# A change to a kernel

A Trainium2 kernel in raw Bass. Each change is traced through the code before it is run; then its result is given, and at the end why.

## The inputs

From the reference program:

~~~python
kernel_name = 'mk_conv_attn_hybrid_d4_conv_nchw128_r4_25f6aa'
~~~

The reference program's inputs, by name, type and shape:

~~~text
x: float32 [16, 32, 16, 16]
L0_conv_w_theta: float32 [4, 32]
L0_conv_w_phi: float32 [4, 32]
L0_conv_w_g: float32 [16, 32]
L0_conv_w_o: float32 [32, 16]
L0_conv_gamma: float32 [1]
L1_conv_gamma: float32 [32]
L1_conv_beta: float32 [32]
L1_conv_W_in: float32 [128, 32]
L1_conv_conv_w: float32 [64, 1, 4]
L1_conv_conv_b: float32 [64]
L1_conv_W_x: float32 [34, 64]
L1_conv_W_dt: float32 [64, 2]
L1_conv_b_dt: float32 [64]
L1_conv_A_log: float32 [64, 16]
L1_conv_D_skip: float32 [64]
L1_conv_W_out: float32 [32, 64]
L1_conv_W_p: float32 [32, 32]
L1_conv_b_p: float32 [32]
L1_conv_s1: float32 [1]
L1_conv_s2: float32 [1]
L2_attn_Wq: float32 [256, 32]
L2_attn_Wk: float32 [256, 32]
L2_attn_Wv: float32 [256, 32]
L2_attn_Wu: float32 [32, 256]
L2_attn_bu: float32 [32]
L2_ffn_router_w: float32 [32, 8]
L2_ffn_router_b: float32 [8]
L2_ffn_expert_w: float32 [8, 32, 32]
L2_ffn_expert_b: float32 [8, 32]
L3_attn_edge_index: int32 [2, 1048576]
L3_attn_edge_values: float32 [1048576]
L3_attn_positions: float32 [65536, 3]
L3_attn_qkv_w: float32 [32, 96]
L3_attn_qkv_b: float32 [96]
L3_attn_proj_w: float32 [32, 32]
L3_attn_proj_b: float32 [32]
L3_attn_gate_w: float32 [4, 1]
L3_attn_gate_b: float32 [4]
L3_ffn_ffn_w1: float32 [33, 19, 32, 128]
L3_ffn_ffn_b1: float32 [33, 19, 128]
L3_ffn_ffn_w2: float32 [33, 19, 128, 32]
L3_ffn_ffn_b2: float32 [33, 19, 32]
L3_ffn_wq: float32 [33, 19, 32, 32]
L3_ffn_wk: float32 [33, 19, 32, 32]
L3_ffn_wv: float32 [33, 19, 32, 32]
L3_ffn_wo: float32 [33, 19, 32, 32]
L3_ffn_attn_mask: bool [33, 19]
L3_ffn_ffn_mask: bool [33, 19]
~~~

## The kernel

This version passes the check below. Parts that the changes do not touch are left out, as marked.

~~~python
from contextlib import ExitStack
import concourse.bass as bass
from concourse import mybir
ALU = mybir.AluOpType
ACT = mybir.ActivationFunctionType
F32 = mybir.dt.float32
BF16 = mybir.dt.bfloat16
I32 = mybir.dt.int32
U32 = mybir.dt.uint32
U8 = mybir.dt.uint8
AX_X = mybir.AxisListType.X
P = 128
C = 32
G = P // C
J = 4
N = 256
NT = J * N
HALF = 512
B = G * J
def broadcast_rows(ap, rows):
    return bass.AP(ap.tensor, ap.offset, [[0, rows]] + [list(x) for x in ap.ap])
def hybrid_kernel(nc, a, out):
    with ExitStack() as ctx:
        def sb(name, shape, dt=F32):
            return ctx.enter_context(nc.sbuf_tensor(name, shape, dt))
        def sem(name):
            return ctx.enter_context(nc.semaphore(name))
        ps = ctx.enter_context(nc.psum_tensor("ps", [P, 8, HALF], F32))
        def bank(k, n=1):
            return ps[:, k:k + n, :].rearrange("p a b -> p (a b)")
# ... lines 31 to 38 left out
        X = sb("X", [P, NT])
# ... lines 40 to 64 left out
        S = 16
# ... lines 66 to 72 left out
        late = sb("late", [P, 32 * P])
# ... lines 74 to 76 left out
        work = sb("work", [P, 23 * NT])
        def area(at, n):
            return work[:, at * NT:(at + n) * NT]
# ... lines 80 to 121 left out
        older, upto, after = band[:, 0, :], band[:, 1, :], band[:, 2, :]
# ... lines 123 to 156 left out
        CHUNK = 16
        GW = CHUNK
        SYMBOL = 6
        SPACE = SYMBOL + 1
# ... lines 161 to 206 left out
        KN = C + 1
# ... lines 208 to 219 left out
        wgt = late[:, 0:BL * KN].rearrange("p (b k) -> p b k", k=KN)
        msk = late[:, 3 * P:3 * P + BL * KN].rearrange("p (b k) -> p b k", k=KN)
        gate3 = late[:, 6 * P:8 * P].rearrange("p (b k) -> p b k", k=C)
# ... lines 223 to 234 left out
        sm3 = sb("sm3", [P, 2, 32])
        NB, NOPS = a["L3_ffn_attn_mask"].shape
        STEPS = NB * NOPS
# ... lines 238 to 244 stand in the diff
        k4 = area(6, 1)
        v4 = area(7, 1)
        p4 = area(8, 1)[:, 0:HALF]
        pt4 = area(9, 1)[:, 0:HALF]
        y4 = area(10, 1)
        w4 = area(11, 1)[:, 0:4 * C].rearrange("p (k c) -> p k c", c=C)
        w1_4 = area(11, 1)[:, HALF:HALF + F]
        w2_4 = area(11, 1)[:, HALF + F:HALF + F + C]
        b1_4 = area(11, 1)[:, HALF + F + C:HALF + F + C + 1]
        b2_4 = area(11, 1)[:, HALF + F + C + 8:HALF + F + C + 9]
        h_t = area(12, 1)[0:C, 0:C]
# ... lines 256 to 279 stand in the diff
        step_chain = sem("step_chain")
        attn_chain = sem("attn_chain")
        ffn_pe = sem("ffn_pe")
        ffn_act = sem("ffn_act")
# ... lines 284 to 383 left out
        normed = sem("normed")
# ... lines 385 to 417 left out
        x_new = sem("x_new")
        stored = sem("stored")
# ... lines 420 to 451 left out
        def load_w2():
# ... lines 453 to 456 left out
            for g in range(G):
# ... lines 458 to 460 left out
                yield rb_row[0:1, g, :], a["L2_ffn_router_b"].rearrange("(o e) -> o e", o=1)
        def load_experts():
            for g in range(G):
                yield e_bd[C * g:C * g + C, g, :].rearrange("p (e c) -> p e c", e=E2), \
                    a["L2_ffn_expert_w"].rearrange("e d c -> d e c")
                yield eb_bd[E2 * g:E2 * g + E2, C * g:C * g + C], a["L2_ffn_expert_b"]
        n_ex = 16 * len(list(load_experts()))
        def load_w3():
# ... lines 469 to 471 left out
            for g in range(G):
                r = slice(C * g, C * g + C)
                yield w_q3[r, r], qkv[:, 0:C]
                yield w_k3[r, r], qkv[:, C:2 * C]
                yield w_p3[r, r], a["L3_attn_proj_w"]
                yield b_q3[r, :], col(qkv_b)[0:C, :]
                yield b_k3[r, :], col(qkv_b)[C:2 * C, :]
                yield b_p3[r, :], col(a["L3_attn_proj_b"])
                for h in range(H3):
                    c = slice(2 * C + hd * h, 2 * C + hd * h + hd)
                    yield w_v3[r, h, hd * h:hd * h + hd], qkv[:, c]
                h, c = g, slice(2 * C + hd * g, 2 * C + hd * g + hd)
                yield b_v3[C * h + hd * h:C * h + hd * h + hd, :], col(qkv_b)[c, :]
                yield gate_w3[r, :], broadcast_rows(a["L3_attn_gate_w"][h, :], C)
                yield gate_b3[r, :], broadcast_rows(a["L3_attn_gate_b"][h:h + 1], C)
        n_w3 = 16 * len(list(load_w3()))
        n_w2 = 16 * len(list(load_w2()))
# ... lines 489 to 512 stand in the diff
        def chained(eng, chain):
            count = [0]
            def link(ins):
                count[0] += 1
                ins.then_inc(chain, 1)
                eng.wait_ge(chain, count[0])
            return link
        def weigh_planes(eng, k, q):
            r = slice(CHUNK * q, CHUNK * (q + 1))
            return eng.tensor_tensor(plane_hot[k],
                                     col_hot[:, r, :].unsqueeze(2).to_broadcast([P, CHUNK, PLANES, C]),
                                     weighed[:, r, :].unsqueeze(3).to_broadcast([P, CHUNK, PLANES, C]),
# ... lines 525 to 531 left out
        def _(sp):
            sp.dma_start(X[:, :].rearrange("p (j n) -> p j n", j=J),
# ... lines 534 to 563 left out
            for i in range(J * S):
# ... lines 565 to 567 left out
                for v in range(2):
                    sp.dma_start(b_buf[i % 4][64 * v:64 * v + 64, :],
                                 broadcast_rows(b_dram[j, S * v + n, :], 64)).then_inc(b_in[i % 4], 16)
# ... lines 571 to 573 left out
            for k, name in enumerate(("attn_mask", "ffn_mask")):
                sp.dma_start(steps_u8[:, k * STEPS:(k + 1) * STEPS],
                             a["L3_ffn_" + name].rearrange("(o b) n -> o (b n)", o=1)).then_inc(dma_m, 16)
            active = sp.alloc_register("sp_active")
            hold(sp, ctrl_ready, 1)
            sp.reg_load(active, ctrl[0:1, 0:1])
            with sp.Fori(0, ROUNDS) as outer:
                with sp.If_ne(active, 0):
# ... lines 582 to 590 stand in the diff
                                        sp.dma_start(dst, src).then_inc(dma_fa, 16)
# ... lines 592 to 606 stand in the diff
            link = chained(pool, pool_chain)
            nc.gpsimd.memset(nat0[:, :, :], 0.0).then_inc(filled, 1)
            nc.gpsimd.memset(wo_nat[:, :], 0.0).then_inc(filled, 1)
            nc.gpsimd.iota(seg_place[:, :], pattern=[[8192, SEG]], base=1, channel_multiplier=0,
                           allow_small_or_imprecise_dtypes=True).then_inc(place_sb, 1)
            link(nc.gpsimd.memset(ident[:, :], 0.0))
            link(nc.gpsimd.affine_select(out=ident[:, :], in_=ident[:, :], compare_op=ALU.not_equal,
                                         fill=1.0, base=0, pattern=[[-1, P]], channel_multiplier=1))
            link(nc.gpsimd.memset(averager[:, :], 0.0))
# ... lines 616 to 626 stand in the diff
                                allow_small_or_imprecise_dtypes=True))
            ones = sum(1 << SYMBOL * k for k in range(PLANES - 1))
            for k, width in ((0, EF), (1, GW)):
                for g in range(G):
                    nc.gpsimd.memset(g_base[:, k, g:g + 1], float(C * width * g + 1 - ones))
            for g in range(G):
                r = slice(C * g, C * g + C)
                link(nc.gpsimd.iota(weight[r, :], pattern=[[0, 1]], base=127 + 2 - 16 * SPACE,
                                    channel_multiplier=SPACE))
                for k, width in ((0, EF), (1, GW)):
                    link(nc.gpsimd.iota(p_base[r, k:k + 1], pattern=[[0, 1]], base=0,
                                        channel_multiplier=width))
# ... lines 639 to 650 left out
            for h in range(G):
                r = slice(C * h, C * h + C)
                link(nc.gpsimd.affine_select(out=diag[r, :], in_=diag[r, :], compare_op=ALU.not_equal,
                                             fill=1.0, base=0, pattern=[[-1, C]], channel_multiplier=1))
# ... lines 655 to 670 left out
            nc.gpsimd.tensor_copy(pick_state[:, :, :, :],
                                  diag[0:BC, :].rearrange("p (v n) -> p n v", v=2).unsqueeze(3)
                                  .to_broadcast([BC, S, 2, 64])).then_inc(w_rows_sb, 1)
# ... lines 674 to 689 left out
            for g in range(G):
                r = slice(C * g, C * g + C)
                link(nc.gpsimd.affine_select(out=head_scale[r, :], in_=head_scale[r, :],
                                             compare_op=ALU.is_ge, fill=0.0, base=0,
                                             pattern=[[-8, H3]], channel_multiplier=1))
                link(nc.gpsimd.affine_select(out=head_scale[r, :], in_=head_scale[r, :],
                                             compare_op=ALU.is_ge, fill=0.0, base=7,
                                             pattern=[[8, H3]], channel_multiplier=-1))
# ... lines 698 to 700 left out
            nc.gpsimd.iota(rank[:, :], pattern=[[-1, E2]], base=E2, channel_multiplier=0,
                           allow_small_or_imprecise_dtypes=True).then_inc(filled, 1)
# ... lines 703 to 707 left out
            def gather(i, done=gathered):
                nc.gpsimd.indirect_dma_start(
                    out=hit[:, i // C, 0, i % C:i % C + 1], out_offset=None,
                    in_=a["L3_attn_edge_values"].rearrange("(e o) -> e o", o=1),
                    in_offset=bass.IndirectOffsetOnAxis(ap=tab_i[:, i:i + 1], axis=0)).then_inc(done, 16)
# ... lines 713 to 727 left out
            pool.wait_ge(x_new, 2 * 2)
# ... lines 729 to 733 left out
            with pool.If(more > 0):
                pool.wait_ge(gathered, 16 * 2 * C)
                with pool.Fori(0, EDGES // (P * GW)) as t:
# ... lines 737 to 741 left out
                    pool.sem_inc(loop_passed, 1)
# ... lines 743 to 752 left out
            def window_bands(u):
# ... lines 754 to 758 left out
                nc.gpsimd.tensor_tensor(dst[:, :, :, 0, :], src,
                                        upto.unsqueeze(1).unsqueeze(1).to_broadcast([P, 2, WT, C]), ALU.mult)
                nc.gpsimd.tensor_tensor(dst[:, :, 0:WT - 1, 1, :], src[:, :, 1:, :],
                                        after.unsqueeze(1).unsqueeze(1).to_broadcast([P, 2, WT - 1, C]),
# ... lines 763 to 776 left out
            for h in range(H3):
                for k, dst in ((0, wgt), (1, msk)):
                    nc.gpsimd.dma_start(dst[C * h:C * h + C, :, 0:C],
# ... lines 780 to 785 stand in the diff
            act.wait_ge(proj0, 1)
            nc.scalar.activation(theta, bank(0, 2), ACT.Copy).then_inc(theta_sb, 1)
            act.wait_ge(vb_ps, 1)
# ... lines 789 to 794 left out
            def link(ins):
                n_act[0] += 1
                ins.then_inc(act_chain, 1)
                act.wait_ge(act_chain, n_act[0])
            def inverse_root(dst, src, eps):
                link(nc.scalar.activation(dst, src, ACT.Ln, bias=eps[:, :]))
# ... lines 801 to 838 left out
            for j in range(J):
# ... lines 840 to 843 left out
                nc.scalar.activation(dtu[:, r], pre, ACT.Relu, bias=b_dt[:, :]).then_inc(dt_parts, 1)
            act.wait_ge(dt_parts, J)
            link(nc.scalar.activation(dt_act, dt_act, ACT.Exp, scale=-1.0))
            for j in range(J):
                r = slice(j * NT, (j + 1) * NT)
                nc.scalar.activation(dt_act[:, r], dt_act[:, r], ACT.Ln, bias=1.0).then_inc(dt_log, 1)
# ... lines 850 to 906 left out
            for h in range(H3):
                last = nc.scalar.activation(q3[:, :, h, :], bank(4, 2).rearrange("p (s q) -> p s q", q=C),
                                            ACT.Identity, bias=b_qh[:, h:h + 1],
                                            scale=head_scale[:, h:h + 1])
            last.then_inc(q3_sb, 1)
            for jp in range(2):
                act.wait_ge(v3_ps, jp + 1)
                nc.scalar.activation(v3[jp].rearrange("p (g n) -> p g n", g=G),
                                     bank(4 * jp, 4).rearrange("p (g n) -> p g n", g=G),
                                     ACT.Identity, bias=b_v3[:, :]).then_inc(v3_sb, 1)
            for jp in range(2):
                for j in (2 * jp, 2 * jp + 1):
                    act.wait_ge(s3_shift, j + 1)
                    nc.scalar.activation(s3[j % 2], s3[j % 2], ACT.Exp).then_inc(s3_exp, 1)
                for j in (2 * jp, 2 * jp + 1):
                    act.wait_ge(o3_ps, j + 1)
# ... lines 923 to 928 stand in the diff
            with act.Fori(0, ROUNDS) as outer:
                with act.If_ne(active, 0):
# ... lines 931 to 938 stand in the diff
                                hold(act, attn_pe, ATTN_PE * i + 2)
                                nc.scalar.activation(v4.rearrange("p (g t) -> p g t", g=G), ps[:, 4:8, 0:N],
                                                     ACT.Copy).then_inc(attn_act, 1)
                                for b in range(B):
                                    hold(act, attn_dve, ATTN_DVE * i + 2 + 3 * b)
                                    for h in range(2):
                                        last = nc.scalar.activation(p4[:, h * N:(h + 1) * N],
                                                                    bank(0)[:, h * N:(h + 1) * N], ACT.Exp,
                                                                    bias=nm4[:, h:h + 1], scale=float(C) ** -0.5,
                                                                    accum_out=sm4[:, h:h + 1])
                                    last.then_inc(attn_act, 1)
                                hold(act, attn_pe, ATTN_PE * i + 2 + 3 * B)
                                nc.scalar.activation(y4, bank(2, 2), ACT.Copy).then_inc(attn_act, 1)
# ... lines 952 to 964 stand in the diff
        def _(dve):
            link = chained(dve, dve_chain)
            V = nc.vector
            EH = HALF
            def edges(first, end):
                for piece in range(first, end):
# ... lines 971 to 973 left out
                    at = slice(part * EH, (part + 1) * EH)
                    r_, c_ = e_row[:, c % 2, at], e_col[:, c % 2, at]
                    x_, u_, key = e_x[:, at], e_u[:, at], e_key[:, at]
                    link(V.tensor_tensor(x_, r_, c_, ALU.bitwise_xor))
                    V.scalar_tensor_tensor(u_, x_, 8.0, r_, ALU.mult, ALU.max)
                    V.scalar_tensor_tensor(key, r_, float(C), x_, ALU.mult, ALU.add).then_inc(e_used, 1)
# ... lines 980 to 983 left out
                    link(V.tensor_tensor(per(key), per(key),
                                         seg_place[:, :].unsqueeze(1).to_broadcast([P, EH // SEG, SEG]), ALU.add))
                    link(V.scalar_tensor_tensor(key, u_, float(N), key, ALU.is_lt, ALU.mult))
# ... lines 987 to 1023 left out
            for h in range(2):
                V.scalar_tensor_tensor(X[:, half(h)], bank(4 + h), gamma0[:, :], X[:, half(h)], ALU.mult,
                                       ALU.add).then_inc(x_new, 1)
            dve.wait_ge(x_new, 2)
# ... lines 1028 to 1039 left out
            def norm_half(k, h, dst):
                dve.wait_ge(rstd_sb, 2 * k - 1 + h)
                return V.tensor_tensor(dst[:, half(h)], bank(h), rstd[:, half(h)], ALU.mult)
# ... lines 1043 to 1051 left out
            for h in range(2):
                norm_half(1, h, xn).then_inc(x1_sb, 1)
# ... lines 1054 to 1094 left out
            def hot_rows(k, q):
                for s_ in range(CHUNK):
                    at = CHUNK * q + s_
# ... lines 1098 to 1201 left out
            for h in range(2):
                link(norm_half(2, h, xn))
                V.tensor_scalar(xn[:, half(h)], xn[:, half(h)], ln_g[:, :], ln_b[:, :], ALU.mult,
                                ALU.add).then_inc(normed, 1)
            for h in range(2):
                dve.wait_ge(wp_ps, h + 1)
                V.scalar_tensor_tensor(X[:, half(h)], bank(4 + h), b_p[:, :], X[:, half(h)], ALU.add,
                                       ALU.add).then_inc(x_new, 1)
            more = dve.value_load(over_i[0:1, 0:1], min_val=0, max_val=P)
            with dve.If(more > 0):
# ... lines 1212 to 1215 left out
                with dve.Fori(0, EDGES // (P * GW)) as t:
                    inside = [0]
                    def glink(ins):
# ... lines 1219 to 1221 left out
                        dve.sem_inc(loop_passed, 1)
# ... lines 1223 to 1243 left out
                    dve.sem_inc(gen_done, 1)
                    assert inside[0] == GEN, inside[0]
                table_indices(flink).then_inc(tab_dve, 1)
            def norm(k):
                for h in range(2):
                    norm_half(k, h, xn).then_inc(normed, 1)
            dve.wait_ge(filled, FILLED["alone"])
            for h in range(2):
                dve.wait_ge(rstd_sb, 2 * 3 - 1 + h)
                V.tensor_tensor(xpad[:, 2 * h:2 * h + 2, C:], bank(h).rearrange("p (j t) -> p j t", t=N),
                                rstd[:, half(h)].rearrange("p (j t) -> p j t", t=N), ALU.mult).then_inc(normed, 1)
# ... lines 1255 to 1292 left out
            for h in range(2):
                V.scalar_tensor_tensor(X[:, half(h)], bank(6 + h), b_u[:, :], X[:, half(h)], ALU.add,
                                       ALU.add).then_inc(x_new, 1)
# ... lines 1296 to 1339 left out
            for t in range(TT):
# ... lines 1341 to 1346 left out
                V.tensor_tensor(mix[t % 2].rearrange("p (e g c) -> p g e c", e=E2, g=G),
                                bank(4 + 2 * (t % 2), 2).rearrange("p (g e c) -> p g e c", g=G, c=C),
                                w.to_broadcast([P, G, E2, C]), ALU.mult).then_inc(ex_sb, 1)
            dve.wait_ge(y2_part, TT)
            for h in range(2):
                V.tensor_tensor(X[:, half(h)], X[:, half(h)], bank(2 + h), ALU.add).then_inc(x_new, 1)
# ... lines 1353 to 1366 left out
            def block_scores(j):
# ... lines 1368 to 1374 left out
                link(V.tensor_reduce(mx3[:, k, :], keys, AX_X, ALU.max))
                V.tensor_tensor(keys, keys, mx3[:, k, :].unsqueeze(2).to_broadcast([P, G * BL, KN]),
                                ALU.subtract).then_inc(s3_shift, 1)
            def block_probs(j):
# ... lines 1379 to 1382 left out
                link(V.tensor_reduce(sm3[:, k, :], keys, AX_X, ALU.add))
# ... lines 1384 to 1386 left out
                link(V.tensor_tensor(a_, keys[:, :, 0:C], mx3[:, k, :].unsqueeze(2)
                                     .to_broadcast([P, G * BL, C]), ALU.add))
                link(V.tensor_tensor(a_, a_, sm3[:, k, :].unsqueeze(2).to_broadcast([P, G * BL, C]), ALU.mult))
                four = a3[k].rearrange("p (b g k) -> p b g k", g=G, k=C)
                link(V.tensor_tensor(four, four, gate3[:, :, :].unsqueeze(2).to_broadcast([P, BL, G, C]),
# ... lines 1392 to 1398 left out
                for j in (2 * jp, 2 * jp + 1):
                    block_probs(j)
            dve.wait_ge(p3_ps, 1)
# ... lines 1402 to 1438 stand in the diff
                    ins.then_inc(chain, 1)
                    hold(dve, chain, base + done[0])
                return link_
            active = dve.alloc_register("dve_active")
            hold(dve, ctrl_ready, 1)
            dve.reg_load(active, ctrl[0:1, 0:1])
            with dve.Fori(0, ROUNDS) as outer:
                with dve.If_ne(active, 0):
# ... lines 1447 to 1454 stand in the diff
                                alink = counted(attn_chain, ATTN_LINKS * i, done)
                                hold(dve, attn_pe, ATTN_PE * i + 1)
                                V.tensor_copy(k4, bank(2, 2)).then_inc(attn_dve, 1)
                                for b in range(B):
                                    hold(dve, attn_pe, ATTN_PE * i + 3 + 3 * b)
                                    alink(V.tensor_reduce(mx4, bank(0).rearrange("p (h k) -> p h k", h=2), AX_X,
                                                          ALU.max))
                                    V.tensor_scalar(nm4, mx4, -float(C) ** -0.5, None, ALU.mult).then_inc(attn_dve, 1)
                                    hold(dve, attn_act, ATTN_ACT * i + 3 + b)
                                    alink(V.reciprocal(mx4, sm4))
                                    V.tensor_tensor(p4.rearrange("p (h k) -> p h k", h=2),
                                                    p4.rearrange("p (h k) -> p h k", h=2),
                                                    mx4.unsqueeze(2).to_broadcast([P, 2, N]),
                                                    ALU.mult).then_inc(attn_dve, 1)
                                    hold(dve, attn_pe, ATTN_PE * i + 4 + 3 * b)
                                    alink(V.tensor_copy(pt4, bank(1)))
                                    dve.sem_inc(attn_dve, 1)
                                hold(dve, attn_pe, ATTN_PE * i + 3 + 3 * B)
                                V.tensor_copy(h4, bank(0, 2)).then_inc(attn_dve, 1)
                                hold(dve, attn_dve, ATTN_DVE * i + 2 + 3 * B)
                                V.tensor_copy(mx4, nm4).then_inc(attn_chain, 1)
                                assert done[0] + 1 == ATTN_LINKS
# ... lines 1477 to 1496 stand in the diff
            def keep_warm(count, k):
                for _ in range(count):
                    T.matmul(bank(k), zero_bf[:, :], idle_bf[:, :], start=True, stop=True, skip_group_check=True)
# ... lines 1500 to 1506 left out
            for k in range(3):
                both_halves(2 * k, bd0[:, k, :], X).then_inc(proj0, 1)
# ... lines 1509 to 1527 left out
            for j in range(J):
                for h in range(2):
                    for q in range(2):
                        at = (2 * j + h) * N + q * P
# ... lines 1532 to 1697 left out
            for h in range(2):
                pe.wait_ge(normed, h + 1)
                one_half(4, bd0[:, 3, :], xn, h).then_inc(wp_ps, 1)
            def stream_norm(k, news, free):
                for h in range(2):
                    pe.wait_ge(x_new, 2 * news - 1 + h)
                    one_half(0, centerer[:, :], X, h).then_inc(centred, 1)
# ... lines 1705 to 1711 left out
            with pe.If(more > 0):
                pe.wait_ge(w2_sb, 1)
                with pe.Fori(0, EDGES // (P * GW)) as t:
                    pe.wait_ge(gen_slots, t + 1)
                    pe.sem_inc(loop_passed, 1)
# ... lines 1717 to 1723 left out
            pe.wait_ge(normed, 2 * 2)
# ... lines 1725 to 1797 left out
            pe.wait_ge(normed, 2 * 3)
# ... lines 1799 to 1836 left out
            pe.wait_ge(normed, 2 * 4)
# ... lines 1838 to 1848 left out
            def block_scores(j):
                k = j % 2
                for b in range(BL):
                    at = b % 2 * G * KN
# ... lines 1853 to 1883 left out
            def per_batch(k, weight, src):
                for g in range(G):
                    r = slice(C * g, C * g + C)
                    for h in range(2):
# ... lines 1888 to 1893 stand in the diff
            with pe.Fori(0, ROUNDS) as outer:
                with pe.If_ne(active, 0):
# ... lines 1896 to 1905 stand in the diff
                                    r = slice(C * g, C * g + C)
                                    for t in range(TT):
                                        last = T.matmul(bank(4 + g)[:, t * C:(t + 1) * C], h4[r, t * P:(t + 1) * P],
                                                        w4[r, 2, :], start=True, stop=True)
                                last.then_inc(attn_pe, 1)
                                hold(pe, attn_act, ATTN_ACT * i + 2)
                                hold(pe, attn_dve, ATTN_DVE * i + 1)
                                for b in range(B):
# ... lines 1914 to 1920 left out
                                    hold(pe, attn_dve, ATTN_DVE * i + 3 + 3 * b)
# ... lines 1922 to 1927 left out
                                    hold(pe, attn_dve, ATTN_DVE * i + 4 + 3 * b)
# ... lines 1929 to 1933 left out
                                    last.then_inc(attn_pe, 1)
                                hold(pe, attn_act, ATTN_ACT * i + 3 + B)
                                per_batch(0, w4[:, 3, :], y4).then_inc(attn_pe, 1)
# ... lines 1937 to 1958 stand in the diff
                            pe.reg_load(active, ctrl[0:1, 0:1])
_INS = [
    'x', 'L0_conv_w_theta', 'L0_conv_w_phi', 'L0_conv_w_g',
# ... lines 1962 to 1973 left out
def kernel(**inputs):
# ... lines 1975 to 1980 left out
    for name in _INS:
        a = _np.ascontiguousarray(inputs[name])
        arrays[f"in_{name}"] = a
        aps[name] = nc.dram_tensor(f"in_{name}", a.shape, _mybir.dt.from_np(a.dtype), kind="ExternalInput").ap()
# ... lines 1985 to 1988 left out
~~~

## The check

Each version is built for the chip and then run in the instruction-level simulator with its race detector on. The run must end, and the outputs must be finite and agree with the reference within bounds. A version can fail by a data race, a semaphore race, a deadlock, NaN or inf, wrong values, a read of memory that it has not written, or a refusal by the build. The simulator fills memory that was never written with NaN and refuses most reads of bytes that still belong to an earlier tile.

## Change 1, to the kernel above

~~~diff
--- before.py
+++ after.py
@@ -238,7 +238,6 @@
         F = a["L3_ffn_ffn_w1"].shape[-1]
         ROUNDS = 6
         assert ROUNDS * ROUNDS >= NB
-        NONE = 64
         h4 = area(0, 1)
         hid = area(1, 4)
         q4 = area(5, 1)
@@ -256,24 +255,28 @@
         mx4 = area(12, 1)[:, 64:66]
         nm4 = area(12, 1)[:, 72:74]
         sm4 = area(12, 1)[:, 80:82]
+        x_out = area(13, 1)
+        h_col = area(12, 1)[0:C, 128:128 + C]
+        per_op = lambda t: t.rearrange("p (b o) -> p b o", o=NOPS)
         steps_u8 = late[0:1, 1024:1024 + 320].bitcast(U8)[:, 0:2 * STEPS]
-        steps_f = late[0:1, 1408:1408 + 2 * STEPS].rearrange("p (t o) -> p t o", o=NOPS)
-        picked = late[0:1, 2688:2688 + 2 * STEPS].rearrange("p (t o) -> p t o", o=NOPS)
-        ops_at = sb("ops_at", [1, NB])
-        ops_back = sb("ops_back", [1, NB])
+        steps_f = late[0:1, 1408:1408 + 2 * STEPS]
+        picked = per_op(steps_f[:, 0:STEPS])
+        codes = per_op(late[0:1, 2688:2688 + STEPS])
+        codes_left = per_op(late[0:1, 3328:3328 + STEPS])
+        ops_at = sb("ops_at", [1, NOPS], U32)
+        code_base = per_op(area(12, 1)[0:1, 256:256 + STEPS])
+        code_top = sb("code_top", [1, NB])
         best8 = sb("best8", [1, 8])
         best8_i = sb("best8_i", [1, 8], U32)
-        op_f = sb("op_f", [1, 1])
-        one_hot = sb("one_hot", [1, NB])
-        flags = sb("flags", [1, 2, NB])
-        open_ = sb("open_", [1, NB])
-        from_block = sb("from_block", [1, 1])
-        found = sb("found", [1, 1])
-        next_block = sb("next_block", [1, 1])
-        ctrl_f = sb("ctrl_f", [1, 4])
-        ctrl = sb("ctrl", [1, 4], I32)
+        code8 = sb("code8", [1, 8])
+        one_hot = sb("one_hot", [1, NOPS])
+        later = sb("later", [1, NB])
+        ctrl = sb("ctrl", [1, 1], I32)
         dma_fa = sem("dma_fa")
         dma_f = sem("dma_f")
+        dma_b1 = sem("dma_b1")
+        dma_g = sem("dma_g")
+        ffn_dve = sem("ffn_dve")
         dma_m = sem("dma_m")
         ctrl_ready = sem("ctrl_ready")
         loop_passed = sem("loop_passed")
@@ -489,24 +492,28 @@
         n_w0 = 16 * len(list(load_w0()))
         n_w1 = 16 * len(list(load_w1()))
         QM_BANK = (0, 2, 4, 0) + (4,) * 4
-        def step_weights(at, names, vectors):
-            for dst, name in names:
-                src = a["L3_ffn_" + name].rearrange("b o x y -> (b o) x y")[bass.ds(at, 1), :, :] \
-                    .rearrange("o x y -> (o x) y")
-                yield dst, src if src.shape[0] == P else broadcast_rows(src, G)
-            for dst, name in vectors:
-                src = a["L3_ffn_" + name].rearrange("b o x -> (b o) x")[bass.ds(at, 1), :] \
-                    .rearrange("o x -> x o")
-                yield dst, src if src.shape[0] == P else broadcast_rows(src, G)
+        def step_weight(dst, name, at, copies=G):
+            src = a["L3_ffn_" + name].rearrange("b o x y -> (b o) x y")[bass.ds(at, 1), :, :] \
+                .rearrange("o x y -> (o x) y")
+            return dst, src if copies == 1 else broadcast_rows(src, copies)
         def load_attention_step(at):
-            return step_weights(at, [(w4[:, k, :], name) for k, name in enumerate(("wq", "wk", "wv", "wo"))], [])
-        def load_feeding_step(at):
-            return step_weights(at, [(w1_4, "ffn_w1"), (w2_4, "ffn_w2")], [(b1_4, "ffn_b1"), (b2_4, "ffn_b2")])
+            for k, name in enumerate(("wq", "wk", "wv", "wo")):
+                yield step_weight(w4[:, k, :], name, at)
+        def step_vector(name, at, copies):
+            src = a["L3_ffn_" + name].rearrange("b o x -> (b o) x")[bass.ds(at, 1), :].rearrange("o x -> x o")
+            return src if copies == 1 else broadcast_rows(src, copies)
         N_STEP = 16 * 4
+        def step_flags(eng, active):
+            code = eng.snap(active, min_val=0, max_val=4 * STEPS + 3)
+            return code, code & 1, (code >> 1) & 1
         ATTN_PE = 3 + 3 * B
         ATTN_ACT = 3 + B
         ATTN_DVE = 2 + 3 * B
         FFN_PE = G + 1
+        FFN_ACT = 3
+        FIND, AFTER = 5, 3
+        LINKS = 2 + FIND + AFTER
+        FFN_DVE = 2
         def hold(eng, s_, value):
             eng.wait_ge(s_, value)
             eng.sem_inc(loop_passed, 1)
@@ -582,9 +589,8 @@
                     with sp.Fori(0, ROUNDS) as inner:
                         i = outer * ROUNDS + inner
                         with sp.If_ne(active, 0):
-                            attends = sp.value_load(ctrl[0:1, 1:2], min_val=0, max_val=1)
-                            feeds = sp.value_load(ctrl[0:1, 2:3], min_val=0, max_val=1)
-                            at = sp.value_load(ctrl[0:1, 3:4], min_val=0, max_val=STEPS - 1)
+                            code, attends, feeds = step_flags(sp, active)
+                            at = (STEPS - (code >> 2)).with_bounds(min_val=0, max_val=STEPS - 1)
                             with nc.allow_non_contiguous_dma("small biases"):
                                 with sp.If(attends > 0):
                                     for dst, src in load_attention_step(at):
@@ -592,15 +598,22 @@
                                 with sp.Else():
                                     sp.sem_inc(dma_fa, N_STEP)
                                 with sp.If(feeds > 0):
-                                    for dst, src in load_feeding_step(at):
-                                        sp.dma_start(dst, src).then_inc(dma_f, 16)
+                                    dst, src = step_weight(w1_4, "ffn_w1", at)
+                                    sp.dma_start(dst, src).then_inc(dma_f, 16)
+                                    sp.dma_start(b1_4, step_vector("ffn_b1", at, 1)).then_inc(dma_b1, 16)
+                                    dst, src = step_weight(w2_4, "ffn_w2", at, 1)
+                                    sp.dma_start(dst, src).then_inc(dma_g, 16)
+                                    hold(sp, ffn_act, FFN_ACT * i + 1)
+                                    sp.dma_start(b2_4, step_vector("ffn_b2", at, G)).then_inc(dma_g, 16)
                                 with sp.Else():
-                                    sp.sem_inc(dma_f, N_STEP)
+                                    sp.sem_inc(dma_f, 16)
+                                    sp.sem_inc(dma_b1, 16)
+                                    sp.sem_inc(dma_g, 32)
                             hold(sp, ctrl_ready, i + 2)
                             sp.reg_load(active, ctrl[0:1, 0:1])
             sp.wait_ge(x_new, 2 * 6)
             sp.dma_start(out.rearrange("(j g) c h w -> (g c) j (h w)", g=G),
-                         X[:, :].rearrange("p (j n) -> p j n", j=J)).then_inc(stored, 16)
+                         x_out.rearrange("p (j n) -> p j n", j=J)).then_inc(stored, 16)
             sp.wait_ge(stored, 16)
         @block.gpsimd
         def _(pool):
@@ -616,11 +629,9 @@
             for g in range(G):
                 link(nc.gpsimd.memset(averager[C * g:C * g + C, C * g:C * g + C], 1.0 / C))
             link(nc.gpsimd.memset(eps5[:, :], 1e-5))
-            link(nc.gpsimd.iota(ops_at[:, :], pattern=[[1, NB]], base=0, channel_multiplier=0,
-                                allow_small_or_imprecise_dtypes=True))
-            link(nc.gpsimd.iota(ops_back[:, :], pattern=[[-1, NB]], base=NONE, channel_multiplier=0,
-                                allow_small_or_imprecise_dtypes=True))
-            link(nc.gpsimd.memset(from_block[:, :], 0.0))
+            link(nc.gpsimd.iota(ops_at[:, :].bitcast(I32), pattern=[[1, NOPS]], base=0, channel_multiplier=0))
+            link(nc.gpsimd.iota(code_top[:, :], pattern=[[-4 * NOPS, NB]], base=4 * STEPS + 3,
+                                channel_multiplier=0, allow_small_or_imprecise_dtypes=True))
             link(nc.gpsimd.iota(seg_bits, pattern=[[256, SEG // 8], [0, 8]], base=1 << 30,
                                 channel_multiplier=0))
             link(nc.gpsimd.iota(rows_at[:, :], pattern=[[1, N]], base=0, channel_multiplier=0,
@@ -780,6 +791,8 @@
                                         bias_dram[k, :].rearrange("(b q c) -> q b c", b=BL, c=C)
                                         ).then_inc(bias_in, 16)
             pool.wait_ge(x_new, 2 * 3)
+            link(nc.gpsimd.iota(code_base, pattern=[[-4 * NOPS, NB], [-4, NOPS]], base=4 * STEPS,
+                                channel_multiplier=0, allow_small_or_imprecise_dtypes=True))
             nc.gpsimd.memset(k3, 0.0).then_inc(filled, 1)
         @block.scalar
         def _(act):
@@ -923,6 +936,7 @@
                     nc.scalar.activation(o3[:, j * N:(j + 1) * N], bank(4 * (j % 2))[:, 0:N],
                                          ACT.Copy).then_inc(o3_sb, 1)
             norm_steps(6, eps5)
+            act.sem_inc(ffn_act, 1)
             active = act.alloc_register("act_active")
             hold(act, ctrl_ready, 1)
             act.reg_load(active, ctrl[0:1, 0:1])
@@ -931,8 +945,7 @@
                     with act.Fori(0, ROUNDS) as inner:
                         i = outer * ROUNDS + inner
                         with act.If_ne(active, 0):
-                            attends = act.value_load(ctrl[0:1, 1:2], min_val=0, max_val=1)
-                            feeds = act.value_load(ctrl[0:1, 2:3], min_val=0, max_val=1)
+                            code, attends, feeds = step_flags(act, active)
                             with act.If(attends > 0):
                                 hold(act, attn_pe, ATTN_PE * i + 1)
                                 nc.scalar.activation(q4, bank(0, 2), ACT.Copy).then_inc(attn_act, 1)
@@ -952,13 +965,17 @@
                             with act.Else():
                                 act.sem_inc(attn_act, ATTN_ACT)
                             with act.If(feeds > 0):
-                                hold(act, dma_f, N_STEP * i + N_STEP)
-                                for g in range(G):
+                                hold(act, dma_b1, 16 * i + 16)
+                                for g in range(2):
                                     hold(act, ffn_pe, FFN_PE * i + g + 1)
                                     nc.scalar.activation(hid[:, g * NT:(g + 1) * NT], bank(2 * g, 2), ACT.Relu,
                                                          bias=b1_4).then_inc(ffn_act, 1)
+                                hold(act, ffn_pe, FFN_PE * i + G + 1)
+                                hold(act, step_chain, LINKS * i + 1)
+                                hold(act, dma_g, 32 * i + 32)
+                                nc.scalar.activation(h4, bank(0, 2), ACT.Identity, bias=b2_4).then_inc(ffn_act, 1)
                             with act.Else():
-                                act.sem_inc(ffn_act, G)
+                                act.sem_inc(ffn_act, FFN_ACT)
                             hold(act, ctrl_ready, i + 2)
                             act.reg_load(active, ctrl[0:1, 0:1])
         @block.vector
@@ -1402,37 +1419,33 @@
             for h in range(2):
                 V.scalar_tensor_tensor(X[:, half(h)], bank(2 + h), b_p3[:, :], X[:, half(h)], ALU.add,
                                        ALU.add).then_inc(x_new, 1)
-            for h in range(2):
-                link(norm_half(6, h, h4))
             dve.wait_ge(dma_m, 32)
-            link(V.tensor_copy(steps_f.rearrange("p t o -> p (t o)"), steps_u8))
+            link(V.tensor_copy(steps_f, steps_u8))
+            link(V.scalar_tensor_tensor(codes_left, per_op(steps_f[:, STEPS:]), 2.0, per_op(steps_f[:, 0:STEPS]),
+                                        ALU.mult, ALU.add))
+            link(V.scalar_tensor_tensor(codes, codes_left, 0.0, code_base, ALU.is_gt, ALU.mult))
+            link(V.tensor_tensor(codes, codes, codes_left, ALU.add))
+            link(V.tensor_copy(codes_left, codes))
             def find_step(link):
-                link(V.transpose(h_t, h4[0:C, 0:C]))
                 link(V.max(best8[:, :], h_t[0:1, 0:NOPS]))
                 link(V.max_index(best8_i[:, :], best8[:, :], h_t[0:1, 0:NOPS]))
-                link(V.tensor_copy(op_f[:, :], best8_i[:, 0:1]))
-                link(V.tensor_scalar(one_hot[:, :], ops_at[:, :], op_f[:, :], None, ALU.is_equal))
-                link(V.tensor_tensor(picked, steps_f, one_hot[:, 0:NOPS].unsqueeze(1)
-                                     .to_broadcast([1, 2 * NB, NOPS]), ALU.mult))
-                link(V.tensor_reduce(flags[:, :, :].rearrange("p k b -> p (k b)"), picked, AX_X, ALU.max))
-                link(V.tensor_tensor(open_[:, :], flags[:, 0, :], flags[:, 1, :], ALU.max))
-                link(V.tensor_scalar(one_hot[:, :], ops_at[:, :], from_block[:, :], None, ALU.is_ge))
-                link(V.tensor_tensor(open_[:, :], open_[:, :], one_hot[:, :], ALU.mult))
-                link(V.tensor_tensor(open_[:, :], open_[:, :], ops_back[:, :], ALU.mult))
-                link(V.tensor_reduce(found[:, :], open_[:, :], AX_X, ALU.max))
-                link(V.tensor_scalar(next_block[:, :], found[:, :], -1.0, float(NONE), ALU.mult, ALU.add))
-                link(V.tensor_scalar(one_hot[:, :], ops_at[:, :], next_block[:, :], None, ALU.is_equal))
-                link(V.tensor_tensor(flags[:, :, :], flags[:, :, :], one_hot[:, :].unsqueeze(1)
-                                     .to_broadcast([1, 2, NB]), ALU.mult))
-                link(V.tensor_reduce(ctrl_f[:, 1:3], flags[:, :, :], AX_X, ALU.max))
-                link(V.tensor_scalar(ctrl_f[:, 0:1], found[:, :], 0.0, None, ALU.is_gt))
-                link(V.scalar_tensor_tensor(ctrl_f[:, 3:4], next_block[:, :], float(NOPS), op_f[:, :],
-                                            ALU.mult, ALU.add))
-                link(V.tensor_scalar(ctrl_f[:, 3:4], ctrl_f[:, 3:4], float(STEPS - 1), None, ALU.min))
-                link(V.tensor_scalar(from_block[:, :], next_block[:, :], 1.0, None, ALU.add))
-                return V.tensor_copy(ctrl[:, :], ctrl_f[:, :])
-            FIND = 20
+                link(V.tensor_tensor(one_hot[:, :], ops_at[:, :], best8_i[:, 0:1].to_broadcast([1, NOPS]),
+                                     ALU.is_equal))
+                link(V.tensor_tensor(picked, codes_left, one_hot[:, :].unsqueeze(1)
+                                     .to_broadcast([1, NB, NOPS]), ALU.mult))
+                link(V.max(code8[:, :], picked.rearrange("p b o -> p (b o)")))
+                return V.tensor_copy(ctrl[:, :], code8[:, 0:1])
+            def drop_blocks(link):
+                link(V.tensor_scalar(later[:, :], code_top[:, :], code8[:, 0:1], None, ALU.is_lt))
+                link(V.tensor_tensor(codes_left, codes, later[:, :].unsqueeze(2).to_broadcast([1, NB, NOPS]),
+                                     ALU.mult))
+            link(norm_half(6, 0, h4))
+            link(V.transpose(h_t, h4[0:C, 0:C]))
             find_step(link).then_inc(ctrl_ready, 1)
+            norm_half(6, 1, h4).then_inc(normed, 1)
+            drop_blocks(link)
+            dve.wait_ge(normed, 2 * 4 + 1)
+            link(V.tensor_tensor(x_out, X[:, :], h4, ALU.add))
             def counted(chain, base, done):
                 def link_(ins):
                     done[0] += 1
@@ -1447,8 +1460,7 @@
                     with dve.Fori(0, ROUNDS) as inner:
                         i = outer * ROUNDS + inner
                         with dve.If_ne(active, 0):
-                            attends = dve.value_load(ctrl[0:1, 1:2], min_val=0, max_val=1)
-                            feeds = dve.value_load(ctrl[0:1, 2:3], min_val=0, max_val=1)
+                            code, attends, feeds = step_flags(dve, active)
                             ATTN_LINKS = 3 * B + 1
                             with dve.If(attends > 0):
                                 done = [0]
@@ -1477,20 +1489,33 @@
                             with dve.Else():
                                 dve.sem_inc(attn_dve, ATTN_DVE)
                                 dve.sem_inc(attn_chain, ATTN_LINKS)
-                            done = [1]
-                            slink = counted(step_chain, (FIND + 1) * i, done)
                             with dve.If(feeds > 0):
-                                hold(dve, dma_f, N_STEP * i + N_STEP)
+                                hold(dve, dma_b1, 16 * i + 16)
+                                for g in range(2, G):
+                                    hold(dve, ffn_pe, FFN_PE * i + g + 1)
+                                    V.tensor_scalar(hid[:, g * NT:(g + 1) * NT], bank(2 * g, 2), b1_4, 0.0, ALU.add,
+                                                    ALU.max).then_inc(ffn_dve, 1)
                                 hold(dve, ffn_pe, FFN_PE * i + G + 1)
-                                V.tensor_scalar(h4, bank(0, 2), b2_4, None, ALU.add).then_inc(step_chain, 1)
+                                hold(dve, dma_g, 32 * i + 32)
+                                V.tensor_scalar(h_col, bank(0)[0:C, 0:C], b2_4[0:C, :], None,
+                                                ALU.add).then_inc(step_chain, 1)
+                                hold(dve, step_chain, LINKS * i + 1)
+                                V.transpose(h_t, h_col).then_inc(step_chain, 1)
                             with dve.Else():
+                                dve.sem_inc(ffn_dve, FFN_DVE)
                                 dve.sem_inc(step_chain, 1)
-                            hold(dve, step_chain, (FIND + 1) * i + 1)
+                                V.transpose(h_t, h4[0:C, 0:C]).then_inc(step_chain, 1)
+                            hold(dve, step_chain, LINKS * i + 2)
+                            done = [2]
+                            slink = counted(step_chain, LINKS * i, done)
                             find_step(slink).then_inc(ctrl_ready, 1)
-                            assert done[0] == FIND + 1, done[0]
+                            drop_blocks(slink)
+                            hold(dve, ffn_act, FFN_ACT * i + FFN_ACT + 1)
+                            slink(V.tensor_tensor(x_out, X[:, :], h4, ALU.add))
+                            assert done[0] == LINKS, done[0]
                             hold(dve, ctrl_ready, i + 2)
                             dve.reg_load(active, ctrl[0:1, 0:1])
-            V.tensor_tensor(X[:, :], X[:, :], h4, ALU.add).then_inc(x_new, 2)
+            V.memset(later[:, :], 0.0).then_inc(x_new, 2)
         @block.tensor
         def _(pe):
             T = nc.tensor
@@ -1888,6 +1913,7 @@
                         last = T.matmul(bank(k + h)[r, :], weight[r, :], src[r, h * HALF:(h + 1) * HALF],
                                         start=True, stop=True)
                 return last
+            pe.wait_ge(normed, 2 * 4 + 1)
             active = pe.alloc_register("pe_active")
             hold(pe, ctrl_ready, 1)
             pe.reg_load(active, ctrl[0:1, 0:1])
@@ -1896,10 +1922,10 @@
                     with pe.Fori(0, ROUNDS) as inner:
                         i = outer * ROUNDS + inner
                         with pe.If_ne(active, 0):
-                            attends = pe.value_load(ctrl[0:1, 1:2], min_val=0, max_val=1)
-                            feeds = pe.value_load(ctrl[0:1, 2:3], min_val=0, max_val=1)
+                            code, attends, feeds = step_flags(pe, active)
                             with pe.If(attends > 0):
                                 hold(pe, dma_fa, N_STEP * i + N_STEP)
+                                hold(pe, ffn_act, FFN_ACT * i + 1)
                                 per_batch(0, w4[:, 0, :], h4)
                                 per_batch(2, w4[:, 1, :], h4).then_inc(attn_pe, 1)
                                 for g in range(G):
@@ -1937,22 +1963,28 @@
                             with pe.Else():
                                 pe.sem_inc(attn_pe, ATTN_PE)
                             with pe.If(feeds > 0):
-                                keep_warm(14, 7)
-                                hold(pe, dma_f, N_STEP * i + N_STEP)
+                                keep_warm(4, 7)
+                                hold(pe, dma_f, 16 * i + 16)
                                 hold(pe, attn_dve, ATTN_DVE * i + ATTN_DVE)
+                                hold(pe, ffn_act, FFN_ACT * i + 1)
                                 for g in range(G):
                                     r = slice(C * g, C * g + C)
                                     for h in range(2):
                                         last = T.matmul(bank(2 * g + h), w1_4[r, :], h4[r, h * HALF:(h + 1) * HALF],
                                                         start=True, stop=True)
                                     last.then_inc(ffn_pe, 1)
-                                for g in range(G):
-                                    hold(pe, ffn_act, G * i + g + 1)
+                                hold(pe, dma_g, 32 * i + 32)
+                                for g in (0, 2, 1, 3):
+                                    if g < 2:
+                                        hold(pe, ffn_act, FFN_ACT * i + g + 2)
+                                    else:
+                                        hold(pe, ffn_dve, FFN_DVE * i + g - 1)
                                     for h in range(2):
                                         last = T.matmul(bank(h)[C * g:C * g + C, :], w2_4,
                                                         hid[:, g * NT + h * HALF:g * NT + (h + 1) * HALF],
                                                         start=True, stop=True)
                                 last.then_inc(ffn_pe, 1)
+                                keep_warm(8, 7)
                             with pe.Else():
                                 pe.sem_inc(ffn_pe, FFN_PE)
                             hold(pe, ctrl_ready, i + 2)
~~~

### Trace

1. The diff, in order.
   - Buffers: `NONE`, the flag tiles and the 4-wide `ctrl` go. New are `x_out` (area 13), `h_col` and `code_base` (area 12), `codes`/`codes_left` (`late`), `code_top`, `code8`, `later`, a U32 `ops_at` and a one-word `ctrl`.
   - Semaphores: `dma_b1`, `dma_g` and `ffn_dve` are new.
   - Helpers: the weight loaders are split, `step_flags` decodes `active`, and FFN_ACT=3, LINKS=10, FFN_DVE=2.
   - SP: split feed DMAs, a hold on `ffn_act`, and output from `x_out`.
   - Pool: new iotas, `code_base` being written after `x_new` reaches 6.
   - ACT: one initial `ffn_act`, two Relus, and an Identity into `h4`.
   - DVE: code-based search, `x_out` sums, hid g=2,3, `h_col`.
   - PE: waits on `normed` and `ffn_act`, w2 order 0,2,1,3, and warm matmuls on bank 7.

2. Does the code reproduce the old search? `codes_left = 2*ffn + attn`. Where that is positive, `code_base = 4*(STEPS - idx)` is added. The largest picked code is therefore the earliest open block for the chosen op. `code & 1` is attention and `(code >> 1) & 1` is feeding. `STEPS - (code >> 2)` gives idx: idx 0 gives STEPS-STEPS=0, and the last gives STEPS-1. An active code is at least 5, so the bounds hold, and code 0 stops the loop.

3. Does `drop_blocks` keep exactly the later blocks? `code_top[b] = 4*STEPS+3-4*NOPS*b`. The smallest code in block b0 is `4*STEPS-4*NOPS*b0-4*NOPS+5`, which is `code_top[b0+1]+2`. The largest equals `code_top[b0]`. So `is_lt` is false at b0 and true from b0+1. That matches `from_block = next_block + 1`. Small integers are exact in fp32.

4. Are the operands ready and in range? `steps_f` is 1408 to at most 2688, `codes` ends by 3328 and `codes_left` by 3968, inside 4096. The old constants bound STEPS at 640, so `code_base` ends by column 896 of area 12, clear of `h_col` 128:160 and `h_t` 0:32. `picked` overlays `steps_f` only after the linked reads. `one_hot` compares two U32 tiles holding small indices, converted to fp32 by the engine.

5. Chain counts. `find_step` links max, max_index, one-hot, product and max: 5 = FIND. `drop_blocks` links 2 and the `x_out` sum 1: AFTER=3. With the first two increments that is LINKS=10. A feeding step raises `step_chain` from 10i to 10i+1 (`h_col`), then 10i+2 (transpose). A skipping step does it by `sem_inc` and transpose. Step 0 ends at 10, and step 7 starts at 70. The assert agrees.

6. DMA counts. In step i, `dma_f` and `dma_b1` each gain 16 and `dma_g` gains 32, on both branches. The two `dma_g` DMAs share a semaphore, but every reader waits for 32i+32, the full count of both through step i. The Trainium skill's DMA page says only the full count means data has landed, and the full count is what is awaited. PE's wait for b2 is not circular: SP holds on 3i+1, and at i=0 that is `act.sem_inc(ffn_act, 1)`.

7. Does a weight DMA overwrite weights still in use? `ctrl_ready` i+2 follows `h_col`, which follows ffn_pe 5i+5. PE's w1 and w2 reads are then complete, and so are both engines' `b1_4` reads, since PE held for `ffn_act` and `ffn_dve`. ACT's Identity may still be reading `b2_4`. That DMA alone is fenced by `hold(sp, ffn_act, FFN_ACT * i + 1)`, which needs the Identity of step i-1.

8. Suspicion: `ctrl_ready` now precedes ACT's Identity completion. Can ACT run ahead and `sem_inc(ffn_act, FFN_ACT)` in step i+1, meeting DVE's hold of 3i+4 early? That branch needs feeds=0, and an active code then has attends=1. ACT first holds on `attn_pe` ATTN_PE*(i+1)+1. PE reaches that increment only after `hold(pe, ffn_act, FFN_ACT * i + 1)` with i+1, that is 3i+4, the Identity itself. In a feeding step the new Relus wait for `ffn_pe`, behind the same hold. The suspicion closes.

9. PSUM in a feeding step. w1 fills banks 0-1, 2-3, 4-5 and 6-7. ACT drains the first two pairs and DVE the other two. w2 g=0 writes banks 0-1 after 3i+2; g=2 waits 2i+1, g=1 waits 3i+3, g=3 waits 2i+2. Each `hid` part is therefore complete. Bank 0-1 writes cannot meet ACT's g=0 read, as g=0 goes first. `keep_warm(8, 7)` follows the wait for DVE's read of bank 7.

10. Do DVE's `h_col` and ACT's Identity collide on bank 0 quadrant 0? The PSUM page makes read against read an error too. ACT has `hold(act, step_chain, LINKS * i + 1)`, reached when `h_col` completes. The next PE write of banks 0-1 holds on `ffn_act` 3i+4.

11. `h4` writers and readers. ACT writes it after ffn_pe 5i+5, so PE's w1 reads are done, and the previous `x_out` sum was linked. DVE sums `x_out` after 3i+4. In an attention step DVE's copy into `h4` is held on `attn_dve` before the transpose. A step with neither h4 writer cannot be active.

12. Start-up. `normed` reaches 8 in the earlier layers by the visible PE waits, and 9 after the second half. PE and the first `x_out` sum both wait for 9. The first half is linked before `ctrl_ready` 1. PE's first write of banks 0-1 thus follows both DVE reads.

13. `ctrl` reuse. Before DVE rewrites it in step i+1, SP's load precedes the DMAs awaited, ACT's load precedes its `attn_act`/`ffn_act` increments, and PE's its matmuls. All lie upstream of DVE on an active branch.

14. End. The last `x_out` sum is waited for, then `V.memset(later...)` raises `x_new` by 2 to 12, and SP stores `x_out`. With no active step the first sum supplies it.

15. Areas 12 and 13 in earlier layers. `code_base` is written early, after `x_new` 6, just before the `k3` memset on Pool; the lines mapping the middle layers' areas are left out. `x_out` is first written once the last projection is consumed. The linked iota precedes `filled`, but the wait on that last `filled` is also left out. Nothing printed shows a conflict.

16. Engine rules. DVE reads PSUM with an SBUF pointer scalar, one tensor from PSUM, legal. Pool iotas write SBUF only. The w2 outputs sit at quadrants 0, 32, 64 and 96.

17. Weighing: no printed line yields a fault. The riskiest new access is ACT's late write of `h4` after `ctrl_ready` has released the next step; the `ffn_act` 3i+4 holds on PE and DVE close it. What remains is the unseen use of area 12. The forecast is a pass.

Verdict before the run: it passes the check (chance of passing: 80 in 100).

### Result

The version passed the check. It also gave the right result on a Trainium2 chip.

## Why change 1 passed

A near version failed with a data race:

~~~text
RaceCondition: Single-core race (core 0)
WRITE(work) without proper synchronization with prior op READ(work) which is Activation instruction #213, but this WRITE is only synchronized with Activation instructions through #212. The current op is SDMA packets on HWDGE queue of SP (qSPDynamicHW) engines 0,1,2,3 (#293 on engine 0).
Prior Instruction I-2047 : ACT Activation out=[dt.float32@work_set:[[23552, 128], [1, 1024]]] in=[dt.float32@ps_set:[[4096, 128], [1, 1024]], dt.float32@work_set+11944:[[23552, 128], [1, 1]], 1, 0] func=ActivationFunctionType.Identity  update:S[ffn_act]++1
[cut]
~~~

From that version to this one:

~~~diff
--- before.py
+++ after.py
@@ -604,4 +604,5 @@
                                     dst, src = step_weight(w2_4, "ffn_w2", at, 1)
                                     sp.dma_start(dst, src).then_inc(dma_g, 16)
+                                    hold(sp, ffn_act, FFN_ACT * i + 1)
                                     sp.dma_start(b2_4, step_vector("ffn_b2", at, G)).then_inc(dma_g, 16)
                                 with sp.Else():
@@ -936,4 +937,5 @@
                                          ACT.Copy).then_inc(o3_sb, 1)
             norm_steps(6, eps5)
+            act.sem_inc(ffn_act, 1)
             active = act.alloc_register("act_active")
             hold(act, ctrl_ready, 1)
@@ -1509,5 +1511,5 @@
                             find_step(slink).then_inc(ctrl_ready, 1)
                             drop_blocks(slink)
-                            hold(dve, ffn_act, FFN_ACT * i + FFN_ACT)
+                            hold(dve, ffn_act, FFN_ACT * i + FFN_ACT + 1)
                             slink(V.tensor_tensor(x_out, X[:, :], h4, ALU.add))
                             assert done[0] == LINKS, done[0]
@@ -1924,4 +1926,5 @@
                             with pe.If(attends > 0):
                                 hold(pe, dma_fa, N_STEP * i + N_STEP)
+                                hold(pe, ffn_act, FFN_ACT * i + 1)
                                 per_batch(0, w4[:, 0, :], h4)
                                 per_batch(2, w4[:, 1, :], h4).then_inc(attn_pe, 1)
@@ -1964,5 +1967,5 @@
                                 hold(pe, dma_f, 16 * i + 16)
                                 hold(pe, attn_dve, ATTN_DVE * i + ATTN_DVE)
-                                hold(pe, ffn_act, FFN_ACT * i)
+                                hold(pe, ffn_act, FFN_ACT * i + 1)
                                 for g in range(G):
                                     r = slice(C * g, C * g + C)
@@ -1974,5 +1977,5 @@
                                 for g in (0, 2, 1, 3):
                                     if g < 2:
-                                        hold(pe, ffn_act, FFN_ACT * i + g + 1)
+                                        hold(pe, ffn_act, FFN_ACT * i + g + 2)
                                     else:
                                         hold(pe, ffn_dve, FFN_DVE * i + g - 1)
~~~

The tightest place is the reload of `b2_4`. DVE raises `ctrl_ready` after its own small `h_col`, so SP enters the next step while ACT's Identity may still read `b2_4`. No other wait on SP covers that read: `ctrl_ready` follows ACT's Relus, not the Identity. The line that covers it is `hold(sp, ffn_act, FFN_ACT * i + 1)`. With `act.sem_inc(ffn_act, 1)` and three increments per step, 3i+1 includes the Identity of step i-1, and at i=0 the lone increment meets it.

The near version lacks that hold. Its message names the Identity reading `work_set+11944`; area 11 starts at 11264, which leaves 680 columns, the offset of `b2_4` if F is 128. ACT was ordered only through #212, while the Identity is #213. The write is not named, but is likely the `ffn_b2` DMA: it uses engines 0 to 3, and a copy broadcast over G=4 rows is cut four ways, as the Trainium skill's DMA page has it.

PE's attention hold on `FFN_ACT * i + 1` stops ACT from adding its skip increments before the Identity completes, so the count cannot be met early. Whether that hold alone is needed was not run. The deciding rule, that a reload must wait for its last reader, comes from the code and message.

The trace in hindsight. The forecast was right. Step 7 decided it: it named the Identity's late read of `b2_4` and the SP hold that fences it, and step 8 showed that the count cannot be met early. Step 17 ranked ACT's write of `h4` first, a different access from the one the near run tripped over, but step 7 had already closed that one. Step 15 rested on left-out lines for area 12 and the wait on the last `filled`; the pass shows no such conflict in the simulator, and the chip run gave the right result.

To carry over. When a control signal is moved ahead of an engine's last read of a reloaded buffer, check that the DMA refilling it still waits for that read to complete, and that no skip branch can raise the awaited count early.
